# Transformer block with LayerNorm, rotary causal attention and a gated feed-forward network

A Trainium2 kernel in raw Bass, and a series of changes to it. Each change is traced through the code, then its result is given.

`prep` normalises the input, projects it to Q, K and V, applies the query and key norms and the rotary tables, and leaves V in `vres` and the Q and K parts in DRAM. `attention` runs eight units of four heads: PE writes scores into `p_s`, ACT takes the exponential into `probs`, the pool engine masks the diagonal blocks and refills `V`, and PE accumulates into `p_o`, which DVE divides by the denominators. Its buffers start at `second_at`, over the second half of `vres`, so that half is kept in `v_second` and reloaded unit by unit. `mix` applies the output projection and `ffn` the gated network. Each engine has its own program, and counting semaphores, some of them seeded at the start of a block, order the engines and the DMAs.

## The inputs

The reference program's inputs, by name, type and shape:

~~~text
L0_attn_x: float32 [2, 2048, 256]
L0_attn_Wq: float32 [256, 256]
L0_attn_Wk: float32 [256, 256]
L0_attn_Wv: float32 [256, 256]
L0_attn_Wo: float32 [256, 256]
L0_attn_q_norm_w: float32 [16]
L0_attn_k_norm_w: float32 [16]
L0_ffn_w1_w: float32 [1024, 256]
L0_ffn_w1_s: float32 [1024]
L0_ffn_w2_w: float32 [1024, 256]
L0_ffn_w2_s: float32 [1024]
L0_ffn_h1_w: float32 [1024, 1024]
L0_ffn_h1_s: float32 [1024]
L0_ffn_h2_w: float32 [1024, 1024]
L0_ffn_h2_s: float32 [1024]
L0_ffn_w3_w: float32 [256, 1024]
L0_ffn_w3_s: float32 [256]
~~~

## The kernel

This version passes the check below. Parts that the changes do not touch are left out, as marked.

~~~python
from contextlib import ExitStack
import numpy as np
import concourse.bass as bass
from concourse import mybir
F32 = mybir.dt.float32
F32R = mybir.dt.float32r
I32 = mybir.dt.int32
ALU = mybir.AluOpType
ACT = mybir.ActivationFunctionType
AX = mybir.AxisListType
P = 128
B, T, D = 2, 2048, 256
H, HD = 16, 16
HID = 1024
NT = B * T // P
TPB = T // P
DC = D // P
HC = HID // P
QH = 4
NU = B * H // QH
QW = 512
NQT = T // QW
KPQ = QW // P
ROWS = 4 * HD + 1
STRIP = 32
LN_EPS = 1e-5
RMS_EPS = 1e-6
MASKED = -1e30
TG = 4
NG = NT // TG
MAX_SCORE = 40.0
W_CHUNK = 2048
W_CHUNKS = (2 * D * HID + 2 * HID * HID + HID * D) // P // W_CHUNK
W_KEPT = 8
# ... lines 35 to 37 left out
    def __init__(self, nc, start):
        self.nc, self.at = nc, start
# ... lines 40 to 43 left out
def at(it, per, n):
    return it * per + n
def wait(eng, sem, value):
    if not isinstance(value, int) or value > 0:
        eng.wait_ge(sem, value)
def wait_apart(eng, passed, sem, value):
    eng.wait_ge(sem, value)
    eng.sem_inc(passed, 1)
class Chain:
    def __init__(self, eng, passed, sem, base=0):
        self.eng, self.passed, self.sem, self.base, self.n = eng, passed, sem, base, 0
    def __call__(self, ins):
        self.n += 1
        ins.then_inc(self.sem, 1)
        wait_apart(self.eng, self.passed, self.sem, self.base + self.n)
def ahead(it, j):
    return (it + j // TG, j % TG)
# ... lines 61 to 75 left out
        for kb in reversed(range(k0)):
            for h in range(QH):
                banks.append(([(kb, h, 0, 512, 0)], []))
        out.append((qt, banks))
    return out
def score_groups():
    pairs = {3: 2, 2: 3, 1: 1, 0: 2}
    groups = []
    for qt, banks in score_banks():
        n = pairs[qt]
        cuts = [3] * ((len(banks) - 2 * n) // 3) + [2] * n
        assert sum(cuts) == len(banks)
        at_ = 0
        for i, c in enumerate(cuts):
            groups.append((qt, banks[at_:at_ + c], i == len(cuts) - 1))
            at_ += c
    return groups
GROUPS = score_groups()
NGR = len(GROUPS)
NPB = 6
LAG = 2
assert NGR % NPB == 0
HAS_TRI = [any(tri for _, tri in banks) for _, banks, _ in GROUPS]
NMASK = sum(HAS_TRI)
FIRST = {}
for _i, (_qt, _banks, _) in enumerate(GROUPS):
    for _items, _ in _banks:
        FIRST.setdefault(_items[0][0] // KPQ, _i)
LAST = {qt: i for i, (qt, _, ends) in enumerate(GROUPS) if ends}
def build(nc, x, wq, wk, wv, wo, qw, kw, cos, sin, wffn, w1s, w2s, h1s, h2s, w3s, out):
    def dram(name, shape):
        return nc.dram_tensor(name, shape, F32, kind="Internal").ap()
    qk_parts = dram("qk_parts", [2, 2, B, H * HD, T])
    neg_max = dram("neg_max", [B * H, T])
    v_second = dram("v_second", [H // QH, P, TPB * QH * HD])
    attn_t = dram("attn_t", [B, H * HD, T])
    x2_s = dram("x2_s", [NT, P, D])
    xf_t = dram("xf_t", [D, B * T])
    with ExitStack() as top:
        g = Shared()
        g.passed = top.enter_context(nc.semaphore("passed"))
        g.kq_in = [top.enter_context(nc.semaphore(f"kq_in{i}")) for i in range(NQT)]
# ... lines 118 to 124 left out
        g.Wr = Arena(nc, weights_at)("Wr", [P, W_CHUNKS, W_CHUNK], F32R)
        g.Wf = Arena(nc, weights_at)("Wf", [P, W_CHUNKS, W_CHUNK])
        work = Arena(nc, work_at)
        g.QT = work("QT", [P, QH, T], F32R)
        g.KT = work("KT", [P, QH, T], F32R)
        g.V = work("V", [P, TPB, QH, STRIP])
        second_at = work.at + NU // B * TPB * QH * HD * 4
        g.vres = work("vres", [P, NU, TPB, QH * HD])
        rest_at = work.at
        prep(nc, g, Arena(nc, weights_at), Arena(nc, rest_at), x, wq, wk, wv, qw, kw, cos, sin, qk_parts, neg_max,
             v_second)
        rowmax(nc, g, Arena(nc, weights_at), qk_parts, neg_max)
        attention(nc, g, Arena(nc, second_at), wffn, qk_parts, neg_max, v_second, attn_t)
        after = Arena(nc, weights_at + W_CHUNKS * W_CHUNK * 4)
        mix(nc, g, after, x, wo, wffn, attn_t, x2_s, xf_t)
        ffn(nc, g, Arena(nc, weights_at + W_CHUNKS * W_CHUNK * 4), wffn, w1s, w2s, h1s, h2s, w3s, x2_s, xf_t, out)
def prep(nc, g, low, high, x, wq, wk, wv, qw, kw, cos, sin, qk_parts, neg_max, v_second):
    ident, vres, passed = g.ident, g.vres, g.passed
    with ExitStack() as ctx:
        s_ = high
        def ps(name, shape):
            return ctx.enter_context(nc.psum_tensor(name, shape, F32))
        def sem(name):
            return ctx.enter_context(nc.semaphore(name))
        X = low("X", [P, NT, D])
        shift = low("shift", [B * H, T])
        W = s_("W", [P, DC, 3 * D])
        C = s_("C", [P, TPB, HD // 2])
        S = s_("S", [P, TPB, HD // 2])
# ... lines 154 to 212 left out
        with nc.Block() as block:
            @block.sync
            def _(sp):
                for s in range(2):
                    sp.nop().then_inc(parts_out[s], 64)
                for i in range(4):
                    n = NT // 4
# ... lines 220 to 231 left out
                sp.wait_ge(shift_ready, 1)
                sp.dma_start(neg_max, shift[:]).then_inc(shift_out, 16)
                def parts(it):
                    for s in range(2):
# ... lines 236 to 241 left out
                                    parts_out[s], 16)
                with sp.Fori(0, NG // B) as it:
                    parts(it)
                for s in range(2):
                    sp.wait_ge(parts_out[s], (NG // B + 1) * 64)
                sp.wait_ge(ones_in, 16)
                for piece in reversed(range(NQT)):
                    load_quad_piece(sp, qk_parts, g.QT, g.KT, 0, piece, g.kq_in[piece])
                with sp.Fori(NG // B, NG) as it:
                    parts(it)
                sp.wait_ge(v_ready, NT)
                sp.dma_start(v_second.rearrange("u p e -> p u e"),
                             vres[:, H // QH:NU].rearrange("p u k e -> p u (k e)")).then_inc(v_out, 16)
                sp.wait_ge(v_out, 16)
                for s in range(2):
                    sp.wait_ge(parts_out[s], (NG + 1) * 64)
                sp.wait_ge(shift_out, 16)
            @block.gpsimd
            def _(pool):
                pool.memset(ident[:], 0.0).then_inc(ident_ready, 1)
                pool.wait_ge(ident_ready, 1)
                pool.affine_select(out=ident[:], in_=ident[:], compare_op=ALU.not_equal, fill=1.0, base=0,
                                   pattern=[[-1, P]], channel_multiplier=1).then_inc(ident_ready, 1)
                pool.memset(shift[:], 0.0).then_inc(zeros_ready, 1)
                pool.memset(g.V[:], 1.0).then_inc(pads_ready, 1)
                pool.memset(g.KT[:].bitcast(F32), 0.0).then_inc(pads_ready, 1)
                pool.memset(g.QT[:].bitcast(F32), 0.0).then_inc(pads_ready, 1)
                def body(it, first, last):
                    for j in range(TG):
                        s = j % 2
                        pool.wait_ge(rb_ready, at(it, TG, j + 1))
                        pool.tensor_tensor(rc[:, s, :], ra[:, s, :], rb[:, s, :], ALU.add).then_inc(rc_ready, 1)
                        pool.wait_ge(rc_ready, at(it, TG, j + 1))
                        pool.wait_ge(ri_ready, at(it, TG, j + 1))
                        wait(pool, tq_ready, at(it, TG, j - 1))
                        pool.tensor_tensor(rd[:, s, :].rearrange("p (g d) -> p g d", d=HD),
                                           rc[:, s, :].rearrange("p (g d) -> p g d", d=HD),
                                           ri[:, s, :].unsqueeze(2).to_broadcast([P, 2 * H, HD]),
                                           ALU.mult).then_inc(rd_ready, 1)
                peeled(pool, NG, body)
            @block.scalar
            def _(act):
                act.wait_ge(var_ready, 1)
                nc.scalar.activation(std[:], mv[:, :, 1], ACT.Sqrt).then_inc(std_ready, 1)
                def put_xn(it, j):
                    s, t = j % 2, it * TG + j
                    wait(act, xt_ready, at(it, TG, j - 1))
                    nc.scalar.activation(xn[:, s, :], X[:, t, :], ACT.Identity, bias=nmr[:, bass.ds(t, 1)],
                                         scale=rstd[:, bass.ds(t, 1)]).then_inc(xn_ready, 1)
                def put_xnT(it, j):
                    s = j % 2
# ... lines 293 to 300 left out
                def body(it, first, last):
                    for j in range(TG):
                        s = j % 2
                        if not (last and j >= TG - 2):
                            put_xn(*ahead(it, j + 2))
                        if not (last and j == TG - 1):
                            put_xnT(*ahead(it, j + 1))
                        act.wait_ge(qkv_ready, at(it, TG, j + 1))
                        wait(act, ms_ready, at(it, TG, j - 1))
                        nc.scalar.activation(sq[:, s, :], p_qk[s][:], ACT.Square).then_inc(sq_ready, 1)
                        nc.scalar.copy(
                            vres[:, bass.ds((it // (NG // B)) * (H // QH), H // QH),
                                 (it % (NG // B)) * TG + j, :],
                            p_v[s][:].rearrange("p (u e) -> p u e", e=QH * HD)).then_inc(v_ready, 1)
                        act.wait_ge(ms_ready, at(it, TG, j + 1))
                        wait(act, ri_ready, at(it, TG, j - 1))
                        nc.scalar.activation(rms[:, s, :], ms[:, s, :], ACT.Sqrt).then_inc(rms_ready, 1)
                        if not (first and j < 2):
                            put_hi(*ahead(it, j - 2))
                act.wait_ge(norm_ready, 1)
                put_xn(0, 0)
                put_xn(0, 1)
# ... lines 323 to 327 left out
            def _(dve):
# ... lines 329 to 333 left out
                for t in range(NT):
                    if t == 0:
                        dve.wait_ge(dve_step, NT)
                    nc.vector.bn_aggr(mv[:, t, :], stats[:, t, :]).then_inc(dve_step, 1)
                dve.wait_ge(dve_step, 2 * NT)
                nc.vector.tensor_scalar(mv[:, :, 1], mv[:, :, 1], LN_EPS, None, ALU.add).then_inc(var_ready, 1)
                step = Chain(dve, passed, dve_step, 2 * NT)
                dve.wait_ge(std_ready, 1)
                step(nc.vector.reciprocal(rstd[:], std[:]))
                nc.vector.scalar_tensor_tensor(out=nmr[:], in0=mv[:, :, 0], scalar=-1.0, in1=rstd[:],
                                               op0=ALU.mult, op1=ALU.mult).then_inc(norm_ready, 1)
                dve.wait_ge(tab_in, 64)
                step(nc.vector.tensor_scalar(nw[:, 0, :], nw_raw[:, 0, :], HD ** -0.5, None, ALU.mult))
                step(nc.vector.tensor_copy(nw[:, 1, :], nw_raw[:, 1, :]))
                half = HD // 2
                for qk in range(2):
                    for a in range(2):
                        own = nw[:, qk, a * half:(a + 1) * half].unsqueeze(1).to_broadcast([P, TPB, half])
                        other = nw[:, qk, (1 - a) * half:(2 - a) * half].unsqueeze(1).to_broadcast([P, TPB, half])
                        dst = slice(a * half, (a + 1) * half)
                        step(nc.vector.tensor_tensor(T1[:, :, qk, dst], C[:], own, ALU.mult))
                        step(nc.vector.scalar_tensor_tensor(out=T2[:, :, qk, dst], in0=S[:],
                                                            scalar=1.0 if a else -1.0, in1=other,
                                                            op0=ALU.mult, op1=ALU.mult))
                step(nc.vector.tensor_reduce(w_max[:], nw[:], AX.X, ALU.max, apply_absolute_value=True))
                step(nc.vector.tensor_tensor(w_prod[:], w_max[:, 0:1], w_max[:, 1:2], ALU.mult))
                step(nc.vector.tensor_scalar(g.qk_small[:], w_prod[:], MAX_SCORE / HD, None, ALU.is_le))
                step(nc.vector.tensor_scalar(w_prod[:], w_prod[:], float(HD), None, ALU.mult))
                dve.wait_ge(zeros_ready, 1)
                nc.vector.tensor_scalar(shift[:], shift[:], w_prod[0:B * H, 0:1], None,
                                        ALU.subtract).then_inc(shift_ready, 1)
                def put_lo(it, j):
# ... lines 366 to 368 left out
                    nc.vector.tensor_tensor(lo[:, h, :, (j % 2) * P:(j % 2 + 1) * P], p_tq[s][:],
                                            hi[:, h, :, (j % 2) * P:(j % 2 + 1) * P].bitcast(F32),
                                            ALU.subtract).then_inc(lo_ready, 1)
                def body(it, first, last):
                    for j in range(TG):
                        s = j % 2
                        pos = (it % (NG // B)) * TG + j
                        dve.wait_ge(sq_ready, at(it, TG, j + 1))
                        wait(dve, rms_ready, at(it, TG, j - 1))
                        nc.vector.tensor_reduce(ms[:, s, :], sq[:, s, :].rearrange("p (g d) -> p g d", d=HD),
                                                AX.X, ALU.add).then_inc(reduced, 1)
                        dve.wait_ge(reduced, at(it, TG, j + 1))
                        nc.vector.tensor_scalar(ms[:, s, :], ms[:, s, :], 1.0 / HD, RMS_EPS,
                                                ALU.mult, ALU.add).then_inc(ms_ready, 1)
                        wait(dve, rc_ready, at(it, TG, j - 1))
                        dve.wait_ge(sq_ready, at(it, TG, j + 1))
                        qk4 = p_qk[s][:].rearrange("p (k h d) -> p k h d", k=2, d=HD)
                        ra4 = ra[:, s, :].rearrange("p (k h d) -> p k h d", k=2, d=HD)
                        rb4 = rb[:, s, :].rearrange("p (k h d) -> p k h d", k=2, d=HD)
                        nc.vector.tensor_tensor(ra4, qk4, T1[:, pos].unsqueeze(2).to_broadcast([P, 2, H, HD]),
                                                ALU.mult)
                        for a in range(2):
                            ins = nc.vector.tensor_tensor(
                                rb4[:, :, :, a * half:(a + 1) * half], qk4[:, :, :, (1 - a) * half:(2 - a) * half],
                                T2[:, pos, :, a * half:(a + 1) * half].unsqueeze(2).to_broadcast([P, 2, H, half]),
                                ALU.mult)
                        ins.then_inc(rb_ready, 1)
                        dve.wait_ge(rms_ready, at(it, TG, j + 1))
                        wait(dve, rd_ready, at(it, TG, j - 1))
                        nc.vector.reciprocal(ri[:, s, :], rms[:, s, :]).then_inc(ri_ready, 1)
                        if not (first and j < 2):
                            put_lo(*ahead(it, j - 2))
# ... lines 401 to 404 left out
            def _(pe):
                pe.wait_ge(ident_ready, 2)
                def turn_x(it, j):
# ... lines 408 to 410 left out
                    for c in range(DC):
                        ins = pe.transpose(p_tp[s][:, c, :], xn[:, s, c * P:(c + 1) * P], ident[:])
                    ins.then_inc(xt_ready, 1)
                def turn_qk(it, j):
                    s = j % 2
                    pe.wait_ge(rd_ready, at(it, TG, j + 1))
                    wait(pe, lo_ready, at(it, TG, j - 1))
                    for c in range(4):
                        ins = pe.transpose(p_tq[s][:, c, :], rd[:, s, c * P:(c + 1) * P], ident[:])
                    ins.then_inc(tq_ready, 1)
                def body(it, first, last):
                    for j in range(TG):
                        s = j % 2
                        if not (last and j == TG - 1):
                            turn_x(*ahead(it, j + 1))
                        pe.wait_ge(xnT_ready, at(it, TG, j + 1))
                        wait(pe, rb_ready, at(it, TG, j - 1))
                        for c in range(DC):
                            pe.matmul(p_qk[s][:], xnT[:, s, c, :], W[:, c, 0:2 * D], start=(c == 0),
                                      stop=(c == DC - 1))
                        wait(pe, v_ready, at(it, TG, j - 1))
                        for c in range(DC):
                            ins = pe.matmul(p_v[s][:], xnT[:, s, c, :], W[:, c, 2 * D:3 * D], start=(c == 0),
                                            stop=(c == DC - 1))
                        ins.then_inc(qkv_ready, 1)
                        if not (first and j < 2):
                            turn_qk(*ahead(it, j - 2))
# ... lines 438 to 453 left out
def rowmax(nc, g, s_, qk_parts, neg_max):
    QT, KT, ident, passed = g.QT, g.KT, g.ident, g.passed
    with ExitStack() as ctx:
        def sem(name):
            return ctx.enter_context(nc.semaphore(name))
# ... lines 459 to 463 left out
        p_s = [ctx.enter_context(nc.psum_tensor(f"p_s{i}", [P, T], F32)) for i in range(2)]
# ... lines 465 to 473 left out
        NR = QH * TPB
        NLOAD = 8 * NQT * 16
        def unbounded(eng):
            return eng.If(eng.value_load(g.qk_small[0:1, 0:1], min_val=0, max_val=1) == 0)
        with nc.Block() as block:
            @block.sync
            def _(sp):
                with unbounded(sp):
                    for piece in range(NQT):
                        load_quad_piece(sp, qk_parts, QT, KT, 0, piece, loaded)
                    with sp.Fori(0, NU) as u:
                        wait_apart(sp, passed, turned, u + 1)
                        for piece in range(NQT):
                            load_quad_piece(sp, qk_parts, QT, KT, (u + 1) % NU, piece, loaded)
                        wait_apart(sp, passed, neg_ready, u + 1)
                        sp.dma_start(neg_max.rearrange("(u h) (t p) -> u (h t) p", h=QH, p=P)[u],
                                     neg[:].bitcast(F32)).then_inc(neg_out, 16)
                    sp.wait_ge(neg_out, NU * 16)
                    sp.wait_ge(loaded, (NU + 1) * NLOAD)
            @block.gpsimd
            def _(pool):
                with unbounded(pool):
                    pool.memset(future_f[:], 0.0).then_inc(consts, 1)
                    pool.wait_ge(consts, 1)
                    pool.affine_select(out=future_f[:], in_=future_f[:], compare_op=ALU.is_ge, fill=MASKED, base=0,
                                       pattern=[[-1, P]], channel_multiplier=1).then_inc(consts, 1)
            @block.tensor
            def _(pe):
                with unbounded(pe):
                    pe.wait_ge(consts_r, 2)
                    with pe.Fori(0, NU) as u:
                        pe.wait_ge(loaded, at(u, NLOAD, NLOAD))
                        for n in range(NR):
                            h, qb = n // TPB, n % TPB
                            buf = p_s[n % 2]
                            pe.wait_ge(mx_ready, at(u, NR, n + 1))
                            keys = (qb + 1) * P
                            q = QT[0:4 * HD, h, qb * P:(qb + 1) * P]
                            for k0 in range(0, keys - P, QW):
                                k1 = min(k0 + QW, keys - P)
                                pe.matmul(buf[:, k0:k1], q, KT[0:4 * HD, h, k0:k1], start=True, stop=True)
                            pe.matmul(buf[:, keys - P:keys], q, KT[0:4 * HD, h, keys - P:keys], start=True, stop=False)
                            pe.matmul(buf[:, keys - P:keys], ident_r[:], future[:], start=False,
                                      stop=True).then_inc(rows_ready, 1)
                        wait_apart(pe, passed, mx_ready, at(u, NR, NR + 2))
                        pe.transpose(p_s[0][0:NR, 0:P], mx[:], ident[:]).then_inc(turned, 1)
                        pe.wait_ge(neg_ready, u + 1)
            @block.vector
            def _(dve):
                with unbounded(dve):
                    dve.wait_ge(consts, 2)
                    nc.vector.tensor_copy(future[:], future_f[:]).then_inc(consts_r, 1)
                    nc.vector.tensor_copy(ident_r[:], ident[:]).then_inc(consts_r, 1)
                    dve.nop().then_inc(mx_ready, 2)
                    with dve.Fori(0, NU) as u:
                        for n in range(NR):
                            keys = (n % TPB + 1) * P
                            dve.wait_ge(rows_ready, at(u, NR, n + 1))
                            nc.vector.tensor_reduce(mx[:, n:n + 1], p_s[n % 2][:, 0:keys], AX.X,
                                                    ALU.max).then_inc(mx_ready, 1)
                        dve.wait_ge(turned, u + 1)
                        nc.vector.tensor_scalar(neg[:], p_s[0][0:NR, 0:P], -1.0, None, ALU.mult).then_inc(neg_ready, 1)
                        dve.wait_ge(neg_out, at(u, 16, 16))
def attention(nc, g, s_, wffn, qk_parts, neg_max, v_second, attn_t):
    QT, KT, V, vres, kq_in, passed = g.QT, g.KT, g.V, g.vres, g.kq_in, g.passed
    with ExitStack() as ctx:
        def sem(name):
            return ctx.enter_context(nc.semaphore(name))
        probs = [s_(f"probs{i}", [P, 3 * QW]) for i in range(NPB)]
        o_sb = [s_(f"o_sb{i}", [P, QW]) for i in range(2)]
        den = s_("den", [P, QW])
        staged = s_("staged", [P, W_CHUNK])
        o_norm = [s_(f"o_norm{i}", [P, QW]) for i in range(2)]
        p_s = [ctx.enter_context(nc.psum_tensor(f"p_sc{i}", [P, 3 * QW], F32)) for i in range(2)]
        p_o = [ctx.enter_context(nc.psum_tensor(f"p_o{i}", [P, QW], F32)) for i in range(2)]
        w_in = sem("w_staged")
        v_loaded = sem("v_loaded")
        w_step = sem("w_step")
        v_in = sem("v_in")
        scores_ready = sem("scores_ready")
# ... lines 554 to 561 left out
        NDMA = 9 * 16
        with nc.Block() as block:
            @block.sync
            def _(sp):
                for s in range(2):
                    sp.nop().then_inc(o_out[s], 64)
                for piece in reversed(range(NQT)):
                    load_shift(sp, neg_max, QT, 0, piece, kq_in[piece])
                sp.dma_start(staged[:], wffn[0]).then_inc(w_in, 16)
                def body(u, last, load_v=False):
                    b, quad = u // (H // QH), u % (H // QH)
                    for i, piece in enumerate(reversed(range(NQT))):
                        if not last:
                            wait_apart(sp, passed, scores_ready, at(u, NGR, LAST[piece] + 1))
                            load_quad_piece(sp, qk_parts, QT, KT, u + 1, piece, kq_in[piece])
                            load_shift(sp, neg_max, QT, u + 1, piece, kq_in[piece])
                        if i == 1 and not last:
                            wait_apart(sp, passed, w_step, at(u, 3, 3))
                            sp.dma_start(staged[:], wffn[u + 1]).then_inc(w_in, 16)
                        wait_apart(sp, passed, o_ready, at(u, NQT, i + 1))
                        for h in range(QH):
                            sp.dma_start(attn_t[b].rearrange("(q h d) t -> q h d t", h=QH, d=HD)[
                                quad, h, :, piece * QW:(piece + 1) * QW],
                                o_norm[i % 2][h * STRIP:h * STRIP + HD, :]).then_inc(o_out[i % 2], 16)
                    if load_v:
                        wait_apart(sp, passed, v_in, at(u, NQT, NQT))
                        sp.dma_start(vres[:, u].rearrange("p k e -> p (k e)"), v_second[u]).then_inc(v_loaded, 16)
                with sp.Fori(0, H // QH) as u:
                    body(u, False, load_v=True)
                with sp.Fori(H // QH, NU - 1) as u:
                    body(u, False)
                body(NU - 1, True)
                for s in range(2):
                    sp.wait_ge(o_out[s], (NU * NQT // 2 + 1) * 64)
            @block.gpsimd
            def _(pool):
                def put_v(u, piece):
                    nc.gpsimd.tensor_copy(V[:, piece * KPQ:(piece + 1) * KPQ, :, 0:HD],
                                          vres[:, u % (H // QH), piece * KPQ:(piece + 1) * KPQ, :].rearrange(
                                              "p k (h d) -> p k h d", d=HD)).then_inc(v_in, 1)
                for piece in reversed(range(NQT)):
                    put_v(0, piece)
                def mask(buf, kinds):
                    b0 = 0
                    while b0 < len(kinds):
                        tri, m = kinds[b0], b0 + 1
                        if len(tri) == 1:
                            while m < len(kinds) and kinds[m] == tri:
                                m += 1
                            v = buf[:, b0 * QW:m * QW].rearrange("p (n c) -> p n c", c=QW)[:, :, 0:P]
                        elif tri:
                            v = buf[:, b0 * QW:m * QW].rearrange("p (a c) -> p a c", c=P)[
                                :, 0:tri[1] // P + 1:tri[1] // P, :]
                        if tri:
                            ins = nc.gpsimd.affine_select(out=v, in_=v, compare_op=ALU.is_ge, fill=0.0, base=0,
                                                          pattern=[[0, v.shape[1]], [1, P]],
                                                          channel_multiplier=-1)
                        b0 = m
                    return ins
                def body(u, last, second):
                    n = 0
                    for i, (qt, banks, ends) in enumerate(GROUPS):
                        if HAS_TRI[i]:
                            n += 1
                            wait_apart(pool, passed, probs_ready, at(u, NGR, i + 1 + 2))
                            mask(probs[i % NPB], [tuple(tri) for _, tri in banks]).then_inc(masked, 1)
                            if not HAS_TRI[(i + 1) % NGR] or GROUPS[(i + 1) % NGR][0] != qt:
                                if not last and qt < NQT - 1:
                                    wait_apart(pool, passed, probs_used, at(u, NGR, LAST[qt + 1] + 1 + NPB))
                                    if second:
                                        pool.wait_ge(v_loaded, at(u, 16, 32 - (H // QH) * 16))
                                    put_v(u + 1, qt + 1)
                    if not last:
                        pool.wait_ge(probs_used, at(u, NGR, LAST[0] + 1 + NPB))
                        put_v(u + 1, 0)
                with pool.Fori(0, H // QH - 1) as u:
                    body(u, False, False)
                with pool.Fori(H // QH - 1, NU - 1) as u:
                    body(u, False, True)
                body(NU - 1, True, False)
            @block.scalar
            def _(act):
                act.nop().then_inc(probs_ready, 2)
                with act.Fori(0, NU) as u:
                    for i, (qt, banks, ends) in enumerate(GROUPS):
                        n = len(banks) * QW
                        act.wait_ge(scores_ready, at(u, NGR, i + 1))
                        act.wait_ge(probs_used, at(u, NGR, i + 1))
                        nc.scalar.activation(probs[i % NPB][:, 0:n], p_s[i % 2][:, 0:n],
                                             ACT.Exp).then_inc(probs_ready, 1)
            @block.tensor
            def _(pe):
                pe.nop().then_inc(probs_used, NPB)
                def scores(u, i):
                    qt, banks, _ = GROUPS[i]
                    for piece in range(NQT):
                        if i == FIRST[piece]:
                            pe.wait_ge(kq_in[piece], at(u, NDMA, NDMA))
                    pe.wait_ge(probs_ready, at(u, NGR, i + 1))
                    for n, (items, _) in enumerate(banks):
                        for kb, h, q0, w, c in items:
                            ins = pe.matmul(p_s[i % 2][:, n * QW + c:n * QW + c + w],
                                            KT[:, h, kb * P:(kb + 1) * P],
                                            QT[:, h, qt * QW + q0:qt * QW + q0 + w],
                                            start=True, stop=True)
                    ins.then_inc(scores_ready, 1)
                def values(u, i):
                    qt, banks, ends = GROUPS[i]
                    order = NQT - 1 - qt
                    if i == 0 or GROUPS[i - 1][0] != qt:
                        pe.wait_ge(o_copied, at(u, NQT, order + 1))
                    if qt == NQT - 1:
                        piece = min(kb for items, _ in banks for kb, *_ in items) // KPQ
                        pe.wait_ge(v_in, at(u, NQT, NQT - piece))
                    pe.wait_ge(probs_ready, at(u, NGR, i + 1 + 2))
                    if HAS_TRI[i]:
                        pe.wait_ge(masked, at(u, NMASK, sum(HAS_TRI[:i + 1])))
                    for n, (items, _) in enumerate(banks):
                        for kb, h, q0, w, c in items:
                            ins = pe.matmul(p_o[order % 2][h * STRIP:(h + 1) * STRIP, q0:q0 + w],
                                            V[:, kb, h, :], probs[i % NPB][:, n * QW + c:n * QW + c + w],
                                            start=(kb == KPQ * qt), stop=(kb == (0 if qt else 3)),
                                            skip_group_check=True)
                    ins.then_inc(probs_used, 1)
                def body(u, first, last):
                    for i in range(NGR):
                        if i + 2 < NGR:
                            scores(u, i + 2)
                        elif not last:
                            scores(u + 1, i + 2 - NGR)
                        if i >= LAG:
                            values(u, i - LAG)
                        elif not first:
                            values(u - 1, NGR + i - LAG)
                scores(0, 0)
                scores(0, 1)
                peeled(pe, NU, body)
                for i in range(LAG):
                    values(NU - 1, NGR - LAG + i)
            @block.vector
            def _(dve):
                dve.nop().then_inc(o_copied, 2)
                def round_weights(u):
                    dve.wait_ge(w_in, at(u, 16, 16))
                    nc.vector.tensor_copy(g.Wr[:, u, :], staged[:]).then_inc(w_step, 1)
                    dve.wait_ge(w_step, at(u, 3, 1))
                    nc.vector.tensor_tensor(staged[:], staged[:], g.Wr[:, u, :].bitcast(F32),
                                            ALU.subtract).then_inc(w_step, 1)
                    dve.wait_ge(w_step, at(u, 3, 2))
                    nc.vector.tensor_reduce(g.w_diff[:, bass.ds(u, 1)], staged[:], AX.X, ALU.max,
                                            apply_absolute_value=True).then_inc(w_step, 1)
                with dve.Fori(0, NU) as u:
                    for i, qt in enumerate(reversed(range(NQT))):
                        dve.wait_ge(probs_used, at(u, NGR, LAST[qt] + 1 + NPB))
                        nc.vector.tensor_copy(o_sb[i % 2][:], p_o[i % 2][:]).then_inc(o_copied, 1)
                        wait_apart(dve, passed, o_copied, at(u, NQT, i + 1 + 2))
                        nc.vector.stream_shuffle(den[:], o_sb[i % 2][:], [HD] * STRIP).then_inc(den_ready, 1)
                        dve.wait_ge(den_ready, at(u, NQT, i + 1))
                        nc.vector.reciprocal(den[:], den[:]).then_inc(rden_ready, 1)
                        dve.wait_ge(rden_ready, at(u, NQT, i + 1))
                        dve.wait_ge(o_out[i % 2], at(u, 128, 64 * (i // 2) + 64))
                        nc.vector.tensor_tensor(o_norm[i % 2][:], o_sb[i % 2][:], den[:], ALU.mult).then_inc(o_ready, 1)
                        if i == 0:
                            round_weights(u)
def mix(nc, g, s_, x, wo, wffn, attn_t, x2_s, xf_t):
    ident, passed = g.ident, g.passed
    N_LATE = W_CHUNKS - W_KEPT
    with ExitStack() as ctx:
        def sem(name):
            return ctx.enter_context(nc.semaphore(name))
        Wo = s_("Wo", [P, DC, D])
        X = s_("X_again", [P, NT, D])
# ... lines 734 to 745 left out
        p_y = [ctx.enter_context(nc.psum_tensor(f"p_y{j}", [P, D], F32)) for j in range(TG)]
        p_x = [ctx.enter_context(nc.psum_tensor(f"p_x{j}", [P, DC, P], F32)) for j in range(TG)]
# ... lines 748 to 766 left out
        NCH = X2_STEP + TG + TG + 1
        with nc.Block() as block:
            @block.sync
            def _(sp):
                sp.nop().then_inc(stored, 32)
                sp.dma_start(Wo[:], wo.rearrange("(c p) n -> p c n", p=P)).then_inc(wo_in, 16)
                def load(turn):
                    sp.dma_start(at_in[:], attn_t[turn // (NG // B)].rearrange("(c p) t -> p c t", p=P)[
                        :, :, bass.ds((turn % (NG // B)) * QW, QW)]).then_inc(attn_in, 16)
                load(0)
                sp.dma_start(X[:], x.rearrange("(t p) d -> p t d", p=P)).then_inc(x_in, 16)
                for i in range(N_LATE):
                    sp.dma_start(staged[:, i, :], wffn[W_KEPT + i]).then_inc(w_in, 16)
                with sp.Fori(0, NG) as it:
                    wait_apart(sp, passed, y_ready, at(it, TG, TG))
                    load((it + 1) % NG)
                    wait_apart(sp, passed, step_m, at(it, NCH, X2_STEP))
                    sp.dma_start(x2_s.rearrange("(g t) p d -> g p t d", t=TG)[it], x2[:]).then_inc(stored, 16)
                    wait_apart(sp, passed, xfT_ready, at(it, TG, TG))
                    sp.dma_start(xf_t.rearrange("(c p) t -> p c t", p=P)[:, :, bass.ds(it * QW, QW)],
                                 xfT[:]).then_inc(stored, 16)
                sp.wait_ge(stored, (NG + 1) * 32)
                sp.wait_ge(attn_in, (NG + 1) * 16)
            @block.tensor
            def _(pe):
                pe.wait_ge(wo_in, 16)
                with pe.Fori(0, NG) as it:
                    pe.wait_ge(attn_in, at(it, 16, 16))
                    for j in range(TG):
                        for c in range(DC):
                            ins = pe.matmul(p_y[j][:], at_in[:, c, j * P:(j + 1) * P], Wo[:, c, :],
                                            start=(c == 0), stop=(c == DC - 1))
                        ins.then_inc(y_ready, 1)
                    pe.wait_ge(xf_ready, it + 1)
                    for j in range(TG):
                        for c in range(DC):
                            ins = pe.transpose(p_x[j][:, c, :], xf[:, j, c * P:(c + 1) * P], ident[:])
                        ins.then_inc(xt_ready, 1)
                pe.wait_ge(worst_step, 1)
                pe.wait_ge(ones_ready, 1)
                pe.matmul(p_y[0][0:1, 0:1], worst[:], ones[:], start=True, stop=True).then_inc(summed, 1)
            @block.gpsimd
            def _(pool):
                pool.memset(ones[:], 1.0).then_inc(ones_ready, 1)
                for i in range(N_LATE):
                    pool.wait_ge(rounded, i + 1)
                    nc.gpsimd.tensor_tensor(staged[:, i, :], staged[:, i, :], g.Wr[:, W_KEPT + i, :].bitcast(F32),
                                            ALU.subtract).then_inc(diff_ready, 1)
            @block.scalar
            def _(act):
                act.wait_ge(w_in, N_LATE * 16)
                for i in range(N_LATE):
                    nc.scalar.copy(g.Wr[:, W_KEPT + i, :], staged[:, i, :]).then_inc(rounded, 1)
                with act.Fori(0, NG) as it:
                    for k in range(2):
                        act.wait_ge(var_ready, at(it, 2, k + 1))
                        nc.scalar.activation(sd[:, k], mv[:, k, :, 1], ACT.Sqrt).then_inc(std_ready, 1)
                    act.wait_ge(stored, at(it, 32, 32))
                    for j in range(TG):
                        act.wait_ge(xt_ready, at(it, TG, j + 1))
                        nc.scalar.copy(xfT[:, :, j * P:(j + 1) * P], p_x[j][:]).then_inc(xfT_ready, 1)
# ... lines 828 to 869 left out
def ffn(nc, g, s_, wffn, w1s, w2s, h1s, h2s, w3s, x2_s, xf_t, out):
    passed = g.passed
    with ExitStack() as ctx:
        def sem(name):
            return ctx.enter_context(nc.semaphore(name))
        S = s_("Sc", [P, 4, HC])
# ... lines 876 to 887 left out
        NT_ = 3
# ... lines 889 to 895 left out
        NBK = 6
        USES = 2 * HC + HC + HC + TG
        CHUNKS = 3 * HC
        assert USES % NBK == 0 and CHUNKS % NT_ == 0
        bank = [ctx.enter_context(nc.psum_tensor(f"bank{i}", [P, QW], F32)) for i in range(NBK)]
# ... lines 901 to 916 left out
        NCH = TG + TG + 1 + TG
        NPARTS = 2 * CHUNKS
# ... lines 919 to 954 left out
                def body(it, first):
                    wait_apart(sp, passed, pe_ready, at(it, USES, 2 * HC))
                    load_xf((it + 1) % NG)
                    if not first:
                        wait_apart(sp, passed, ob_ready, it)
                        store(it - 1)
                        load_x2(it)
# ... lines 962 to 1040 left out
                    def body(it, first):
                        for m in range(HC):
                            n = 2 * m
                            act.wait_ge(pe_ready, at(it, USES, n + 1))
                            act.wait_ge(h1_ready, at(it, HC, m + 1))
                            nc.scalar.activation(gate[m % 2][:], bank[n % NBK][:], ACT.Silu,
                                                 scale=S[:, 0, m:m + 1]).then_inc(gate_ready, 1)
                        if not first:
                            tail(it - 1)
                        for layer, whole_out in ((2, hb), (3, ha)):
                            for m in range(HC):
                                n = layer * HC + m
                                k = (layer - 1) * HC + m
                                act.wait_ge(pe_ready, at(it, USES, n + 1))
                                if exact:
                                    act.wait_ge(parts_ready, at(it, NPARTS, 2 * k + 2))
                                dst = temp[k % NT_][:] if exact else whole_out[:, m, :]
                                nc.scalar.activation(dst, bank[n % NBK][:], ACT.Gelu,
                                                     scale=S[:, layer, m:m + 1]).then_inc(h23_ready, 1)
# ... lines 1060 to 1137 left out
def kernel(L0_attn_x, L0_attn_Wq, L0_attn_Wk, L0_attn_Wv, L0_attn_Wo, L0_attn_q_norm_w, L0_attn_k_norm_w,
# ... lines 1139 to 1161 left out
    args = [nc.dram_tensor(n, a.shape, mybir.dt.from_np(a.dtype), kind="ExternalInput").ap()
            for n, a in arrays.items()]
    out = nc.dram_tensor("out", (B * T, D), F32, kind="ExternalOutput").ap()
# ... lines 1165 to 1168 left out
~~~

## The check

Each version is built for the chip and then run in the instruction-level simulator with its race detector on. The run must end, and the outputs must be finite and agree with the reference within bounds. A version can fail by a data race (a PSUM bank conflict among them), a semaphore race, a deadlock, NaN or inf, wrong values, a read of memory that it has not written, or a refusal by the build. The simulator fills memory that was never written with NaN and refuses most reads of bytes that still belong to an earlier tile.

## Change 1, to the kernel above

~~~diff
--- before.py
+++ after.py
@@ -128,18 +128,18 @@
         g.QT = work("QT", [P, QH, T], F32R)
         g.KT = work("KT", [P, QH, T], F32R)
         g.V = work("V", [P, TPB, QH, STRIP])
-        second_at = work.at + NU // B * TPB * QH * HD * 4
-        g.vres = work("vres", [P, NU, TPB, QH * HD])
-        rest_at = work.at
+        vres_at, rest_at = work.at, work.at + NU * TPB * QH * HD * 4
+        g.vall = Arena(nc, vres_at)("vall", [P, NU, TPB, QH * HD])
+        g.vres = work("vres", [P, H // QH, TPB, QH * HD])
         prep(nc, g, Arena(nc, weights_at), Arena(nc, rest_at), x, wq, wk, wv, qw, kw, cos, sin, qk_parts, neg_max,
              v_second)
         rowmax(nc, g, Arena(nc, weights_at), qk_parts, neg_max)
-        attention(nc, g, Arena(nc, second_at), wffn, qk_parts, neg_max, v_second, attn_t)
+        attention(nc, g, work, wffn, qk_parts, neg_max, v_second, attn_t)
         after = Arena(nc, weights_at + W_CHUNKS * W_CHUNK * 4)
         mix(nc, g, after, x, wo, wffn, attn_t, x2_s, xf_t)
         ffn(nc, g, Arena(nc, weights_at + W_CHUNKS * W_CHUNK * 4), wffn, w1s, w2s, h1s, h2s, w3s, x2_s, xf_t, out)
 def prep(nc, g, low, high, x, wq, wk, wv, qw, kw, cos, sin, qk_parts, neg_max, v_second):
-    ident, vres, passed = g.ident, g.vres, g.passed
+    ident, vall, passed = g.ident, g.vall, g.passed
     with ExitStack() as ctx:
         s_ = high
         def ps(name, shape):
@@ -251,7 +251,7 @@
                     parts(it)
                 sp.wait_ge(v_ready, NT)
                 sp.dma_start(v_second.rearrange("u p e -> p u e"),
-                             vres[:, H // QH:NU].rearrange("p u k e -> p u (k e)")).then_inc(v_out, 16)
+                             vall[:, H // QH:NU].rearrange("p u k e -> p u (k e)")).then_inc(v_out, 16)
                 sp.wait_ge(v_out, 16)
                 for s in range(2):
                     sp.wait_ge(parts_out[s], (NG + 1) * 64)
@@ -309,7 +309,7 @@
                         wait(act, ms_ready, at(it, TG, j - 1))
                         nc.scalar.activation(sq[:, s, :], p_qk[s][:], ACT.Square).then_inc(sq_ready, 1)
                         nc.scalar.copy(
-                            vres[:, bass.ds((it // (NG // B)) * (H // QH), H // QH),
+                            vall[:, bass.ds((it // (NG // B)) * (H // QH), H // QH),
                                  (it % (NG // B)) * TG + j, :],
                             p_v[s][:].rearrange("p (u e) -> p u e", e=QH * HD)).then_inc(v_ready, 1)
                         act.wait_ge(ms_ready, at(it, TG, j + 1))
~~~

The change splits the V store in two: `prep` writes and spills it through `vall`, while `attention` uses a half-length `vres` placed at the same address, with its other buffers following in `work`. Two things are to be checked: whether `put_v` may read through `vres` the bytes that were written through `vall`, and whether the second half of `vall` is in `v_second` before `attention`'s buffers cover it.

In `prep`, ACT's `nc.scalar.copy` writes V through `vall`, 4096 bytes per partition and unit, eight units from `vres_at`. `vres` starts at the same address with four units, so both names give unit 0 the same bytes in the same layout. In `attention` the pool engine starts with `put_v(0, piece)` for piece 3, which reads key blocks 12 to 15 of `vres[:, 0]`. The write through `vres` there is SP's reload, which waits for `v_in` at 4, a count that the four copies of unit 0 must first supply. At that first read the bytes were written through `vall` alone and still belong to it, so the simulator refuses the read. A chip would fetch the right values.

The second half is in order. SP waits for `v_ready` at `NT`, stores `vall[:, H // QH:NU]` and waits for `v_out` at 16. Only then does it issue `load_shift` in `attention`, whose `kq_in` counts PE needs before any score, and so before ACT fills `probs`. The break is the aliased read.

Verdict: it reads memory that it has not written, or goes out of bounds.

Result: the version read memory that it had not written, or went out of bounds.

~~~text
RuntimeError: Attempt to read data for sbuf tensor vres_59 (id: 16) accessed memory that's potentially conflicting with
  - vall_58 (line 41, 
~~~

## Change 2, to the kernel above

~~~diff
--- before.py
+++ after.py
@@ -79,11 +79,9 @@
         out.append((qt, banks))
     return out
 def score_groups():
-    pairs = {3: 2, 2: 3, 1: 1, 0: 2}
     groups = []
     for qt, banks in score_banks():
-        n = pairs[qt]
-        cuts = [3] * ((len(banks) - 2 * n) // 3) + [2] * n
+        cuts = [1, 1] + [2] * ((len(banks) - 2) // 2)
         assert sum(cuts) == len(banks)
         at_ = 0
         for i, c in enumerate(cuts):
@@ -92,9 +90,10 @@
     return groups
 GROUPS = score_groups()
 NGR = len(GROUPS)
-NPB = 6
-LAG = 2
-assert NGR % NPB == 0
+NPB = 9
+NSB = 3
+LAG = 3
+assert NGR % NPB == 0 and NGR % NSB == 0
 HAS_TRI = [any(tri for _, tri in banks) for _, banks, _ in GROUPS]
 NMASK = sum(HAS_TRI)
 FIRST = {}
@@ -539,12 +538,12 @@
     with ExitStack() as ctx:
         def sem(name):
             return ctx.enter_context(nc.semaphore(name))
-        probs = [s_(f"probs{i}", [P, 3 * QW]) for i in range(NPB)]
+        probs = [s_(f"probs{i}", [P, 2 * QW]) for i in range(NPB)]
         o_sb = [s_(f"o_sb{i}", [P, QW]) for i in range(2)]
         den = s_("den", [P, QW])
         staged = s_("staged", [P, W_CHUNK])
         o_norm = [s_(f"o_norm{i}", [P, QW]) for i in range(2)]
-        p_s = [ctx.enter_context(nc.psum_tensor(f"p_sc{i}", [P, 3 * QW], F32)) for i in range(2)]
+        p_s = [ctx.enter_context(nc.psum_tensor(f"p_sc{i}", [P, 2 * QW], F32)) for i in range(NSB)]
         p_o = [ctx.enter_context(nc.psum_tensor(f"p_o{i}", [P, QW], F32)) for i in range(2)]
         w_in = sem("w_staged")
         v_loaded = sem("v_loaded")
@@ -623,7 +622,7 @@
                     for i, (qt, banks, ends) in enumerate(GROUPS):
                         if HAS_TRI[i]:
                             n += 1
-                            wait_apart(pool, passed, probs_ready, at(u, NGR, i + 1 + 2))
+                            wait_apart(pool, passed, probs_ready, at(u, NGR, i + 1 + NSB))
                             mask(probs[i % NPB], [tuple(tri) for _, tri in banks]).then_inc(masked, 1)
                             if not HAS_TRI[(i + 1) % NGR] or GROUPS[(i + 1) % NGR][0] != qt:
                                 if not last and qt < NQT - 1:
@@ -641,13 +640,13 @@
                 body(NU - 1, True, False)
             @block.scalar
             def _(act):
-                act.nop().then_inc(probs_ready, 2)
+                act.nop().then_inc(probs_ready, NSB)
                 with act.Fori(0, NU) as u:
                     for i, (qt, banks, ends) in enumerate(GROUPS):
                         n = len(banks) * QW
                         act.wait_ge(scores_ready, at(u, NGR, i + 1))
                         act.wait_ge(probs_used, at(u, NGR, i + 1))
-                        nc.scalar.activation(probs[i % NPB][:, 0:n], p_s[i % 2][:, 0:n],
+                        nc.scalar.activation(probs[i % NPB][:, 0:n], p_s[i % NSB][:, 0:n],
                                              ACT.Exp).then_inc(probs_ready, 1)
             @block.tensor
             def _(pe):
@@ -660,7 +659,7 @@
                     pe.wait_ge(probs_ready, at(u, NGR, i + 1))
                     for n, (items, _) in enumerate(banks):
                         for kb, h, q0, w, c in items:
-                            ins = pe.matmul(p_s[i % 2][:, n * QW + c:n * QW + c + w],
+                            ins = pe.matmul(p_s[i % NSB][:, n * QW + c:n * QW + c + w],
                                             KT[:, h, kb * P:(kb + 1) * P],
                                             QT[:, h, qt * QW + q0:qt * QW + q0 + w],
                                             start=True, stop=True)
@@ -673,7 +672,7 @@
                     if qt == NQT - 1:
                         piece = min(kb for items, _ in banks for kb, *_ in items) // KPQ
                         pe.wait_ge(v_in, at(u, NQT, NQT - piece))
-                    pe.wait_ge(probs_ready, at(u, NGR, i + 1 + 2))
+                    pe.wait_ge(probs_ready, at(u, NGR, i + 1 + NSB))
                     if HAS_TRI[i]:
                         pe.wait_ge(masked, at(u, NMASK, sum(HAS_TRI[:i + 1])))
                     for n, (items, _) in enumerate(banks):
@@ -685,16 +684,16 @@
                     ins.then_inc(probs_used, 1)
                 def body(u, first, last):
                     for i in range(NGR):
-                        if i + 2 < NGR:
-                            scores(u, i + 2)
+                        if i + NSB < NGR:
+                            scores(u, i + NSB)
                         elif not last:
-                            scores(u + 1, i + 2 - NGR)
+                            scores(u + 1, i + NSB - NGR)
                         if i >= LAG:
                             values(u, i - LAG)
                         elif not first:
                             values(u - 1, NGR + i - LAG)
-                scores(0, 0)
-                scores(0, 1)
+                for i in range(NSB):
+                    scores(0, i)
                 peeled(pe, NU, body)
                 for i in range(LAG):
                     values(NU - 1, NGR - LAG + i)
~~~

The change cuts the score banks into groups of one and two, with three `p_s` buffers, nine `probs` buffers and a `LAG` of three. Two things are to be checked: whether the seeds and offsets of `probs_ready` and `probs_used` protect every reuse of `p_s` and `probs` without a circular wait, and whether the new cuts cover all banks with `mask` and `put_v` running the right number of times.

`probs_ready` is seeded with 3. The wait of `scores` for `i + 1` means ACT has read group i−3, the previous user of `p_s[i % NSB]`; `i + 1 + NSB` in `mask` and `values` means group i is written. `probs_used` is seeded with 9, so ACT's wait for `i + 1` means group i−9, the previous user of `probs[i % NPB]`, is consumed. At step i PE issues scores i+3, which need ACT's group i: its scores came at step i−3 and its buffer was freed at step i−6. The pool engine waits for the last `values` of tile `qt + 1` after six masks of tile `qt`, and PE issues the scores of the sixth in the same step as those `values`, just before them, so this wait closes no circle. Three two-bank `p_s` and two `p_o` fill eight PSUM banks.

Each query tile has 16 banks per step of `qt` below the diagonal, and ten for diagonal widths 512, 384, 256 and 128 of four heads. Lengths 58, 42, 26 and 10 are even and give 30, 22, 14 and 6 groups: 72, divisible by 9 and 3. Ten diagonal banks make six leading groups, each masked once, so `NMASK` is 24. `put_v` runs once each for `qt` 2, 1 and 0, plus `put_v(u + 1, 0)`: four per unit, matching `NQT`.

Verdict: it passes the check.

Result: the version passed the check.

## Change 3, to the kernel above

~~~diff
--- before.py
+++ after.py
@@ -618,7 +618,7 @@
                                                           channel_multiplier=-1)
                         b0 = m
                     return ins
-                def body(u, last, second):
+                def body(u, last):
                     n = 0
                     for i, (qt, banks, ends) in enumerate(GROUPS):
                         if HAS_TRI[i]:
@@ -627,18 +627,14 @@
                             mask(probs[i % NPB], [tuple(tri) for _, tri in banks]).then_inc(masked, 1)
                             if not HAS_TRI[(i + 1) % NGR] or GROUPS[(i + 1) % NGR][0] != qt:
                                 if not last and qt < NQT - 1:
-                                    wait_apart(pool, passed, probs_used, at(u, NGR, LAST[qt + 1] + 1 + NPB))
-                                    if second:
-                                        pool.wait_ge(v_loaded, at(u, 16, 32 - (H // QH) * 16))
+                                    pool.wait_ge(probs_used, at(u, NGR, LAST[qt + 1] + 1 + NPB))
                                     put_v(u + 1, qt + 1)
                     if not last:
                         pool.wait_ge(probs_used, at(u, NGR, LAST[0] + 1 + NPB))
                         put_v(u + 1, 0)
-                with pool.Fori(0, H // QH - 1) as u:
-                    body(u, False, False)
-                with pool.Fori(H // QH - 1, NU - 1) as u:
-                    body(u, False, True)
-                body(NU - 1, True, False)
+                with pool.Fori(0, NU - 1) as u:
+                    body(u, False)
+                body(NU - 1, True)
             @block.scalar
             def _(act):
                 act.nop().then_inc(probs_ready, 2)
~~~

The change drops the pool engine's wait on `v_loaded`, makes its wait on `probs_used` before `put_v(u + 1, qt + 1)` a plain `wait_ge`, and merges its two loops. Two things are to be checked: whether that wait on `probs_used` is sound without the increment of `passed`, and whether each reload of `vres` from `v_second` is ordered before the `put_v` that reads it.

`wait_apart` is `eng.wait_ge(sem, value)` followed by an increment of `passed`, so the ordering lies in the wait, whose semaphore and value are kept. `probs_used` has a seed of 6, so the wait is met once `values` of group `LAST[qt + 1]` is complete; the tensor engine page says matmuls complete in program order. Tiles run 3, 2, 1, 0, and V's piece `qt + 1` is not needed by tile `qt` or below. `put_v(u + 1, 0)` already uses the plain form.

SP reloads `vres[:, k]` at the end of unit k, after `v_in` reaches 4k+4. In unit k+1 it loads `staged` from `wffn[k + 2]`. Both span 128 partitions, hence 16 DMA engines, and the DMA page says a semaphore increment lands after every earlier write of its engine. DVE waits for that load, `w_in` at 16(k+3), in unit k+2 at `i == 0`. PE's `values(k+3, 0)` needs `o_copied` at 4(k+3)+1, which includes that unit's third copy. `put_v(k+4, 3)` waits for PE's group `LAST[3]` of unit k+3, so it follows the landed reload.

Verdict: it passes the check.

Result: the version passed the check.
